# A change to a kernel

A Trainium2 kernel in raw Bass. Each change is traced through the code before it is run; then its result is given, and at the end why.

## The inputs

From the reference program:

~~~python
kernel_name = 'mk_perceiver_d2_seqx_r4_e5e5e0'
~~~

The reference program's inputs, by name, type and shape:

~~~text
x: float32 [32, 64, 256]
ctx_512: float32 [32, 256, 128]
L0_xattn_Wq: float32 [256, 256]
L0_xattn_Wkv: float32 [512, 128]
L0_xattn_Wo: float32 [256, 256]
L0_attn_w_attn: float32 [256, 768]
L0_attn_b_attn: float32 [768]
L0_attn_w_proj: float32 [256, 256]
L0_attn_b_proj: float32 [256]
L0_ffn_w_gate: float32 [1024, 256]
L0_ffn_w_up: float32 [1024, 256]
L0_ffn_w_down: float32 [256, 1024]
L1_xattn_Wq: float32 [256, 256]
L1_xattn_bq: float32 [256]
L1_xattn_Wk: float32 [128, 256]
L1_xattn_bk: float32 [256]
L1_xattn_Wv: float32 [128, 256]
L1_xattn_bv: float32 [256]
L1_attn_W: float32 [768, 256]
L1_attn_b: float32 [768]
L1_ffn_gate_w: float32 [32, 256]
L1_ffn_gate_bias: float32 [32]
L1_ffn_expert_gate: float32 [32, 128, 256]
L1_ffn_expert_up: float32 [32, 128, 256]
L1_ffn_expert_down: float32 [32, 256, 128]
L1_ffn_shared_gate: float32 [256, 256]
L1_ffn_shared_up: float32 [256, 256]
L1_ffn_shared_down: float32 [256, 256]
~~~

## The kernel

This version passes the check below. Parts that the changes do not touch are left out, as marked.

~~~python
import concourse.bass as bass
from concourse import mybir
from contextlib import ExitStack
F32 = mybir.dt.float32
F32R = mybir.dt.float32r
BF16 = mybir.dt.bfloat16
ALU = mybir.AluOpType
ACT = mybir.ActivationFunctionType
AX = mybir.AxisListType
P = 128
BATCH, SEQ, DIM = 32, 64, 256
CTX, CDIM = 256, 128
HEADS = 16
HD = DIM // HEADS
TOK = BATCH * SEQ
NPAIR = TOK // P
HALF = 2
INNER = 1024
# ... lines 19 to 22 left out
SCALE = float(HD) ** -0.5
NEG = -1e30
GIVEN = {}
def given(s):
    return GIVEN.get(s.name, 0)
def known(i, low):
    return isinstance(i, int) and i < low
# ... lines 30 to 38 left out
    return isinstance(i, int) and i == NPAIR - 1
def upto(n, most):
    return min(n, most) if isinstance(n, int) else n
MAIN, TAIL, PART = "main", "tail", "part"
def long_pipeline(eng, body, first=None, finish=None, once=None):
    if first:
        yield from first()
    else:
        body(-1, 1, True, False, False, False, 1)
# ... lines 48 to 56 stand in the diff
    if finish:
        yield from finish()
        return
    body(NPAIR - 1, 1, False, True, True, True, 0)
    yield TAIL
    body(NPAIR, 0, False, False, True, True, 0)
    body(NPAIR + 1, 1, False, False, False, True, 0)
def routed_pipeline(eng, body, first=None):
    if first:
        yield from first()
    else:
# ... lines 68 to 94 left out
def build(nc, io, out):
    with ExitStack() as ctx:
# ... lines 97 to 105 left out
        ps = ctx.enter_context(nc.psum_tensor("ps", [P, 8, 512], F32))
# ... lines 107 to 110 left out
        causal = sb("causal", [P, SEQ])
        ones = sb("ones", [P, P])
# ... lines 113 to 124 left out
        wq3 = [sb("wq3g", [P, 2, INNER], BF16), sb("wq3u", [P, 2, INNER], BF16), sb("wq3d", [P, 8, DIM], BF16)]
        wsc = sb("wsc", [P, 3]); wrs = sb("wrs", [P, 3])
# ... lines 127 to 129 left out
        s_half = sem("s_half")
        s_w1 = sem("s_w1")
        s_xdone = sem("s_xdone", 1, "vector")
# ... lines 133 to 149 left out
        const_loads = [
            (oddmask, io["c_oddmask"]), (wo1, cin(io["wo1"])), (ones, io["c_ones"]), (headmask, io["c_headmask"]),
# ... lines 152 to 163 left out
        def ln_dve(eng, n, i, u, between=None):
            b = NPAIR * n
            if n == 0:
                if known(i, 2):
                    eng.wait_ge(s_x0, 16)
                elif known(i, 4):
# ... lines 170 to 172 left out
            else:
                eng.wait_ge(s_xdone, given(s_xdone) + b - NPAIR + i + 1)
# ... lines 175 to 180 left out
        def ln_dve2(eng, n, i, u, reader=None, _=0):
            b = NPAIR * n
            eng.wait_ge(ln_rs, b + i + 1)
            if reader is None:
                eng.wait_ge(ln_T, given(ln_T) + lnt[n] + i - 1)
            eng.tensor_scalar(h[:, u, :], X[:, i, :], lnmv[:, u, 0:1], lnrs[:, u, :],
                              ALU.subtract, ALU.mult).then_inc(ln_h, 1)
# ... lines 188 to 200 left out
        def ln_act(eng, n, i, u, bank, readers=None):
# ... lines 202 to 205 left out
        Vs = sb("Vs", [P, 2, HEADS // 2, 2, 2 * HD + 2])
# ... lines 207 to 245 left out
def self_buffers(sb):
    HP = HEADS // 4
    return dict(
        Qs=sb("Qs25", [P, 2, HALF, P]), KT=sb("KT25", [P, 2, HALF, P]), Kbd=sb("Kbd25", [P, 2, HALF, 2, 4 * SEQ]),
        Sm=sb("Sm25", [P, 2, 8 * SEQ]), Pr=sb("Pr25", [P, 2, 8 * SEQ]), PT=sb("PT25", [P, 2, HP, P]),
# ... lines 251 to 253 left out
def cross_heads(nc, ctx, env):
    g = env
    sb, sem, ps, X, io = g["sb"], g["sem"], g["ps"], g["X"], g["io"]
    ident, oddmask, hT = g["ident"], g["oddmask"], g["hT"]
    ln_dve, ln_dve2, ln_pool, ln_pe, ln_act, transpose2 = (g[k] for k in (
        "ln_dve", "ln_dve2", "ln_pool", "ln_pe", "ln_act", "transpose2"))
    ln_hT, s_xdone = g["ln_hT"], g["s_xdone"]
    wq, wkv, wo = g["wq1"], g["wkv1"], g["wo1"]
    NS, NP, NG, OW = 8, 4, 4, 2 * HD
    KEYS = 2 * CTX
    cx = sb("cx", [P, 2, KEYS])
    cxh = sb("cxh", [P, 2, KEYS], F32R); cxl = sb("cxl", [P, 2, KEYS], F32R)
    wkvh = sb("wkvh", [P, 2 * DIM], F32R); wkvl = sb("wkvl", [P, 2 * DIM], F32R)
    Qs = sb("Qs", [P, 2, HALF, P])
    Qbd = sb("Qbd", [P, 2, HALF, 2, 2, SEQ])
# ... lines 269 to 277 left out
    raw3 = [sb("raw3g", [P, 2, INNER]), sb("raw3u", [P, 2, INNER]), sb("raw3d", [P, 8, DIM])]
    QW = 2 * INNER // NPAIR
    rounded = sb("rounded3", [P, 3, QW]); magic = sb("magic", [P, 1])
    absw = sb("absw3", [P, 2 * INNER]); part = sb("part3", [P, 3])
    wq3, wsc, wrs, ones = g["wq3"], g["wsc"], g["wrs"], g["ones"]
    TB, OB, FB, FA = 4, 5, 6, 7
    c_ld = [sem("c_ld0"), sem("c_ld1")]
    c_w = sem("c_w"); c_cxh = sem("c_cxh"); c_cxl = sem("c_cxl"); c_one = sem("c_one")
    c_q = sem("c_q"); c_qe = sem("c_qe"); c_qbd = sem("c_qbd")
    c_k = sem("c_k"); c_ke = sem("c_ke"); c_v = sem("c_v"); c_ve = sem("c_ve")
# ... lines 288 to 291 left out
    q_ld = sem("q_ld"); q_part = sem("q_part"); q_sum = sem("q_sum"); q_sc = sem("q_sc"); q_rs = sem("q_rs")
    q_m = sem("q_m"); q_r = sem("q_r"); q_c = sem("q_c"); s_q3 = sem("s_q3")
    s_const, s_half, s_w1, s_x = g["s_const"], g["s_half"], g["s_w1"], g["s_x"]
# ... lines 295 to 300 left out
    def sync(sp):
        ctxT = io["ctxT"].rearrange("p (n c) -> p n c", c=KEYS)
        def load(i, u):
            reach(sp, c_cxl, i - 1)
# ... lines 305 to 326 left out
    def tensor(eng):
        g["give"](eng, "tensor")
        def scores(i, u, half):
# ... lines 330 to 334 left out
            for b in range(2):
                for p in range(NP):
                    rows = slice(32 * p, 32 * p + 32)
# ... lines 338 to 351 left out
        def mix(i, u, g):
            if g == 0:
                reach(eng, c_on, i)
                eng.wait_ge(c_ve, 2 * i + 2)
                if known(i, 1):
                    eng.wait_ge(c_one, 2)
            eng.wait_ge(c_te, NS * i + 2 * g + 2)
            for b in range(2):
                for kt in range(2):
                    for m in range(4):
                        k, e = 2 * g + m // 2, m % 2
                        ins = eng.matmul(ps[32 * m:32 * m + 32, OB, (2 * g + b) * SEQ:(2 * g + b + 1) * SEQ],
                                         V[:, u, 2 * b + kt, 4 * g + m, :],
                                         PT[:, k % 4, b, kt, SEQ * e:SEQ * (e + 1)],
                                         start=(kt == 0), stop=(kt == 1), tile_position=(0, 32 * m))
            ins.then_inc(c_pv, 1)
        def mixed(i):
            eng.wait_ge(c_os, i + 1)
            for g in range(NG):
                ins = eng.transpose(ps[:, OB, g * P:(g + 1) * P], OS[:, g * P:(g + 1) * P], ident[:, :])
            ins.then_inc(c_ot, 1)
        def normed(i, u):
            if known(i, 1):
                eng.wait_ge(g["s_ident"], 16)
            reach(eng, c_qe, i)
            reach(eng, s_xdone, given(s_xdone) + i - 2)
            ln_pe(eng, 0, i, u, FB)
        def qproj(i, u):
            eng.wait_ge(ln_hT, i + 1)
            if known(i, 1):
                eng.wait_ge(g["s_wq"], 16)
            for m in range(HALF):
                for c in range(2):
                    ins = eng.matmul(ps[:, FB, m * P:(m + 1) * P], wq[:, c, m * P:(m + 1) * P],
                                     hT[:, u, c, :], start=(c == 0), stop=(c == 1))
            ins.then_inc(c_q, 1)
        def kproj(i, u, m):
            if m == 0:
                eng.wait_ge(c_cxl, i + 1)
                reach(eng, c_ke, 2 * i)
                if known(i, 1):
                    eng.wait_ge(c_w, 2)
            else:
                eng.wait_ge(c_ve, 2 * i + 2)
            w = slice(m * P, (m + 1) * P)
            eng.matmul(ps[:, FA, :], wkvh[:, w], cxh[:, u, :], start=True, stop=False)
            eng.matmul(ps[:, FA, :], wkvh[:, w], cxl[:, u, :], start=False, stop=False)
            eng.matmul(ps[:, FA, :], wkvl[:, w], cxh[:, u, :], start=False, stop=True).then_inc(c_k, 1)
        def vproj(i, u, m):
# ... lines 401 to 404 left out
            for t in range(2):
                out, c = ps[:, FA, t * DIM:(t + 1) * DIM], slice((2 * m + t) * P, (2 * m + t + 1) * P)
                eng.matmul(out, cxh[:, u, c], wkvh[:, DIM:2 * DIM], start=True, stop=False)
                eng.matmul(out, cxl[:, u, c], wkvh[:, DIM:2 * DIM], start=False, stop=False)
                ins = eng.matmul(out, cxh[:, u, c], wkvl[:, DIM:2 * DIM], start=False, stop=True)
            ins.then_inc(c_v, 1)
        def tail2(t, u):
            eng.wait_ge(c_on, t + 1)
            eng.wait_ge(c_qe, upto(t + 3, NPAIR))
            transpose2(eng, ps[:, FB, :], On[:, u, :]).then_inc(c_t2, 1)
        def tail3(t, u):
            eng.wait_ge(c_t2e, t + 1)
            if known(t, 1):
                eng.wait_ge(s_const, all_consts)
            for c in range(HALF):
                ins = eng.matmul(ps[:, FB, 0:DIM], OnT[:, u, c, :], wo[:, c, :],
                                 start=(c == 0), stop=(c == 1))
            ins.then_inc(c_wo, 1)
# ... lines 423 to 430 stand in the diff
                vproj(0, 0, 1)
                kproj(0, 0, 1)
                return
            if tail:
                mix(i - 1, v, 2)
                turn(i - 1, 7)
            if front:
                normed(i + 1, v)
                kproj(i + 1, v, 0)
            if mid:
                turn(i, 0)
            if tail:
# ... lines 443 to 447 left out
            if tail:
# ... lines 449 to 461 left out
            if tail:
# ... lines 463 to 465 left out
            if front:
                kproj(i + 1, v, 1)
            if tail:
# ... lines 469 to 473 left out
        def finish():
# ... lines 475 to 493 left out
            yield PART
            mix(i, u, 2)
            turn(i, 7)
            yield PART
            mix(i, u, 3)
            mixed(i)
            yield PART
            tail2(i, u)
# ... lines 502 to 510 stand in the diff
        def first_lows():
            eng.wait_ge(c_w, 1)
            eng.tensor_tensor(wkvl[:, :], wkv[:, :], wkvh[:, :].bitcast(F32), ALU.subtract).then_inc(c_w, 1)
        def rowmax(i, k):
            eng.wait_ge(c_s, NS * i + k + 1)
            eng.tensor_reduce(mx[:, k % NP, :], ps[:, k % NP, :].rearrange("p (a n) -> p a n", a=2),
                              AX.X, ALU.max, negate=True).then_inc(c_max, 1)
        def turned(i, k):
# ... lines 519 to 522 left out
        def denominators(t):
            eng.wait_ge(c_ot, t + 1)
            reach(eng, c_on, t)
            eng.reciprocal(rden[:, :].unsqueeze(2), O[:, :, HD:HD + 1]).then_inc(c_rd, 1)
        def normalise(t, u):
            eng.wait_ge(c_rd, t + 1)
            reach(eng, c_t2, t - 1)
            eng.tensor_tensor(On[:, u, :].rearrange("p (n d) -> p n d", d=HD), O[:, :, 0:HD],
                              rden[:, :].unsqueeze(2).to_broadcast([P, HEADS, HD]), ALU.mult).then_inc(c_on, 1)
        def add_x(t):
            eng.wait_ge(c_wo, t + 1)
            eng.tensor_tensor(X[:, t, :], ps[:, FB, 0:DIM], X[:, t, :], ALU.add).then_inc(s_xdone, 1)
        def body(i, u, front, mid, tail, late, ld):
            v = 1 - u
# ... lines 537 to 546 stand in the diff
                rowmax(i, 0)
                rowmax(i, 1)
            if tail:
                turned(i - 1, 7)
            if mid:
                rowmax(i, 2)
                rowmax(i, 3)
                turned(i, 0)
            if further(i):
                ln_dve(eng, 0, i + 2, u)
            elif leading(i):
# ... lines 558 to 560 left out
            if tail:
# ... lines 562 to 572 left out
            if further(i):
                ln_dve2(eng, 0, i + 2, u)
            elif leading(i):
                ln_dve2(eng, 1, 0, u)
            if tail:
                add_x(i - 1)
            if leading(i):
                eng.wait_ge(s_w1, 16 * len(g["late_loads"]))
                for n in (2, 5):
                    eng.tensor_scalar(g["bqs"][n][:, :], g["bqk"][n][:, 0:2], SCALE, None, ALU.mult).then_inc(s_bq, 1)
        def finish():
# ... lines 584 to 602 left out
            yield TAIL
            add_x(i - 1)
            turned(i, 6)
            yield PART
            turned(i, 7)
            yield PART
            denominators(i)
            normalise(i, u)
            yield PART
# ... lines 612 to 629 stand in the diff
        def exps(i, k):
            eng.wait_ge(c_max, NS * i + k + 1)
            reach(eng, c_t, NS * i + k - 3)
            for b in range(2):
                ins = eng.activation(Pr[:, k % NP, b, :], ps[:, k % NP, b * CTX:(b + 1) * CTX], ACT.Exp,
                                     bias=mx[:, k % NP, b:b + 1])
            ins.then_inc(c_exp, 1)
        def q_out(i, u):
            eng.wait_ge(c_q, i + 1)
            reach(eng, c_qbd, i - 1)
            eng.activation(Qs[:, u, :, :], ps[:, FB, 0:DIM], ACT.Copy, scale=SCALE).then_inc(c_qe, 1)
        def k_out(i, u, m):
            eng.wait_ge(c_k, 2 * i + m + 1)
            reach(eng, c_s, NS * (i - 1))
            eng.activation(KT[:, u, m, :], ps[:, FA, :], ACT.Copy).then_inc(c_ke, 1)
        def cx_high(i, u, ld):
            eng.wait_ge(c_ld[u], 16 * ld)
            reach(eng, c_k, 2 * (i - 1))
            eng.activation(cxh[:, u, :], cx[:, u, :], ACT.Copy).then_inc(c_cxh, 1)
        def v_out(i, u, m):
            eng.wait_ge(c_v, 2 * i + m + 1)
            reach(eng, c_pv, NG * (i - 1))
            eng.activation(V[:, u, 2 * m:2 * m + 2, :, 0:HD],
                           ps[:, FA, :].rearrange("p (t n d) -> p t n d", t=2, d=HD),
# ... lines 654 to 658 left out
        def ot_out(t, u):
            eng.wait_ge(c_t2, t + 1)
            reach(eng, c_wo, t - 1)
            eng.activation(OnT[:, u, :, :], ps[:, FB, 0:DIM], ACT.Copy).then_inc(c_t2e, 1)
        def weight_part(n):
            eng.wait_ge(q_ld, 48)
            if n:
                eng.wait_ge(q_part, n)
            eng.activation(absw[:, :], raw3[n][:, :, :].rearrange("p c n -> p (c n)"), ACT.Abs,
                           accum_out=part[:, n:n + 1]).then_inc(q_part, 1)
        def body(i, u, front, mid, tail, late, ld):
            v = 1 - u
            if opening(i):
                cx_high(0, 0, 1)
                ln_act(eng, 0, 0, 0, FB)
# ... lines 674 to 681 left out
                exps(i, 0)
                exps(i, 1)
            if front:
                ln_act(eng, 0, i + 1, v, FB)
                k_out(i + 1, v, 0)
            if tail:
                o_out(i - 1)
            if mid:
# ... lines 690 to 705 stand in the diff
            if front:
                v_out(i + 1, v, 1)
            if tail:
# ... lines 709 to 720 stand in the diff
            exps(i, 1)
            o_out(i - 1)
            exps(i, 2)
            exps(i, 3)
            yield TAIL
            exps(i, 4)
            exps(i, 5)
            ot_out(i - 1, v)
# ... lines 729 to 736 left out
        eng.activation(wkvh[:, :], wkv[:, :], ACT.Copy).then_inc(c_w, 1)
        yield from long_pipeline(eng, body, finish=finish)
    def gpsimd(eng):
        g["give"](eng, "gpsimd")
        eng.memset(V[:, :, :, :, HD:HD + 1].rearrange("p u t n c -> p (u t n c)"), 1.0).then_inc(c_one, 1)
        eng.memset(V[:, :, :, :, HD + 1:OW].rearrange("p u t n c -> p (u t n) c"), 0.0).then_inc(c_one, 1)
        eng.memset(magic[:, :], ROUND).then_inc(q_m, 1)
        def cx_low(i, u):
            eng.wait_ge(c_cxh, i + 1)
            eng.tensor_tensor(cxl[:, u, :], cx[:, u, :], cxh[:, u, :].bitcast(F32),
                              ALU.subtract).then_inc(c_cxl, 1)
        def spread(i, u):
            eng.wait_ge(c_qe, i + 1)
            if known(i, 1):
                eng.wait_ge(s_const, all_consts)
            reach(eng, c_s, NS * (i - 1))
            eng.tensor_tensor(
                Qbd[:, u, :, :, :, :].rearrange("p h b e q -> p (h b) e q"),
                Qs[:, u, :, :].rearrange("p h (b q) -> p (h b) q", q=SEQ).unsqueeze(2)
                .to_broadcast([P, 2 * HALF, 2, SEQ]),
                oddmask[:, :].unsqueeze(1).unsqueeze(3).to_broadcast([P, 2 * HALF, 2, SEQ]),
                ALU.mult).then_inc(c_qbd, 1)
        def quantise(t):
            at = bass.ds(QW * t, QW) if not isinstance(t, int) else slice(QW * t, QW * (t + 1))
            flat = [w[:, :, :].rearrange("p c n -> p (c n)") for w in raw3]
            out = [w[:, :, :].rearrange("p c n -> p (c n)") for w in wq3]
            if known(t, 1):
                eng.wait_ge(q_rs, 1)
                eng.wait_ge(q_m, 1)
            else:
                eng.wait_ge(s_q3, 3 * t)
            eng.nop(nofuse=True)
            for n in range(3):
                eng.tensor_tensor(rounded[:, n, :], flat[n][:, at], wrs[:, n:n + 1].to_broadcast([P, QW]),
                                  ALU.mult).then_inc(q_r, 1)
            eng.wait_ge(q_r, 4 * t + 3)
            eng.nop(nofuse=True)
            eng.tensor_scalar(rounded[:, :, :], rounded[:, :, :], 1.0, -1.0, ALU.min,
                              ALU.max).then_inc(q_r, 1)
            eng.wait_ge(q_r, 4 * t + 4)
            eng.nop(nofuse=True)
            eng.tensor_scalar(rounded[:, :, :], rounded[:, :, :], ROUND, None, ALU.add).then_inc(q_c, 1)
            eng.wait_ge(q_c, t + 1)
            for n in range(3):
                eng.tensor_tensor(out[n][:, at], rounded[:, n, :], magic[:, :].to_broadcast([P, QW]),
                                  ALU.subtract).then_inc(s_q3, 1)
        def body(i, u, front, mid, tail, late, ld):
            v = 1 - u
            if opening(i):
                eng.wait_ge(s_half, 2)
                ln_pool(eng, 0, 0, 0)
                ln_pool(eng, 0, 1, 1)
                spread(0, 0)
                eng.wait_ge(c_cxl, 1)
                cx_low(1, 1)
                return
            if front:
                spread(i + 1, v)
            if further(i):
                cx_low(i + 2, u)
# ... lines 797 to 803 stand in the diff
                quantise(t)
            yield TAIL
        yield from long_pipeline(eng, body, finish=finish)
    return {"sync": sync, "tensor": tensor, "vector": vector, "scalar": scalar, "gpsimd": gpsimd}
def self_heads(nc, ctx, env, layer):
    g = env
    sb, sem, ps, X = g["sb"], g["sem"], g["ps"], g["X"]
    ident, headmask, causal, hT = g["ident"], g["headmask"], g["causal"], g["hT"]
    ln_dve, ln_dve2, ln_pool, ln_pe, ln_act, transpose2 = (g[k] for k in (
        "ln_dve", "ln_dve2", "ln_pool", "ln_pe", "ln_act", "transpose2"))
    ln_hT, s_xdone = g["ln_hT"], g["s_xdone"]
# ... lines 815 to 825 left out
    V = g["Vs"]
    x_st, x_mv, x_eps, x_rs = (g["x_" + k] for k in ("st", "mv", "eps", "rs"))
    SB = [0, 1]
    FV, FH, TB, OB, FB, FQ = 2, 3, 4, 5, 6, 7
    F0 = FQ if proj else FH
    OW = 2 * HD + 2
    s_w1, late = g["s_w1"], 16 * len(g["late_loads"])
# ... lines 833 to 840 left out
    def given(s):
        return past.get(s.name, GIVEN.get(s.name, 0))
# ... lines 843 to 850 left out
    def tensor(eng):
        g["give"](eng, "tensor")
        def first():
            if layer == 2:
                eng.wait_ge(s_w1, late)
# ... lines 856 to 879 left out
        def settled(eng):
            if layer == 2:
                eng.wait_ge(g["c_te"], 8 * NPAIR)
                eng.wait_ge(g["c_on"], NPAIR)
                eng.wait_ge(s_xdone, given(s_xdone) + NPAIR)
# ... lines 885 to 887 left out
        def scores(i, u, k):
# ... lines 889 to 893 left out
            for b in range(2):
                for r in range(2):
                    rows = slice(64 * r, 64 * r + 64)
                    ins = eng.matmul(ps[SEQ * b:SEQ * (b + 1), SB[r], 0:4 * SEQ],
                                     Qs[rows, u, k, SEQ * b:SEQ * (b + 1)], Kbd[rows, u, k, b, :],
                                     start=True, stop=True, tile_position=(64 * r, SEQ * b))
# ... lines 900 to 906 left out
        def pv(i, u, k):
# ... lines 908 to 911 left out
            for j in range(HP):
                n = HP * k + j
                for b in range(2):
                    q = slice(SEQ * b, SEQ * (b + 1))
                    ins = eng.matmul(ps[q, OB, OW * n:OW * (n + 1)], PT[:, k, j, q], V[:, u, n, b, :],
                                     start=True, stop=True, tile_position=(0, SEQ * b))
# ... lines 918 to 932 left out
        def tail2(t, u):
            eng.wait_ge(a_on, given(a_on) + t + 1)
            transpose2(eng, ps[:, FB, :], On[:, u, :]).then_inc(a_t2, 1)
        def tail3(t, u):
            eng.wait_ge(a_t2e, given(a_t2e) + t + 1)
            eng.wait_ge(s_xdone, given(s_xdone) + base + t)
            for c in range(HALF):
                ins = eng.matmul(ps[:, FB, DIM:2 * DIM], OnT[:, u, c, :], wproj[:, c, :],
                                 start=(c == 0), stop=(c == 1))
            ins.then_inc(a_wo, 1)
        def body(i, u, front, mid, tail, late, ld):
            v = 1 - u
            if mid and not known(i, 1):
# ... lines 946 to 948 left out
            if tail:
                turn(i - 1, v, 1)
            if known(i, 1):
                settled(eng)
            if front and not known(i, 1):
                qkproj(i + 1, v)
            if tail:
# ... lines 956 to 964 left out
            if tail and proj:
# ... lines 966 to 976 left out
            if tail and proj:
# ... lines 978 to 1001 left out
    def vector(eng):
        g["give"](eng, "vector")
        eng.wait_ge(s_w1, late)
        def mask(i, k):
            eng.wait_ge(a_s, given(a_s) + 2 * i + k + 1)
            eng.wait_ge(a_exp, given(a_exp) + 2 * (i - 1) + k + 1)
            S = Sm[:, k, :].rearrange("p (h n) -> p h n", n=SEQ)
            eng.tensor_tensor(Sm[:, k, :].rearrange("p (r h n) -> p r h n", r=2, n=SEQ),
                              ps[:, SB[0]:SB[0] + 2, 0:4 * SEQ].rearrange(
                                  "p r (h n) -> p r h n", n=SEQ),
                              causal[:, :].unsqueeze(1).unsqueeze(1).to_broadcast([P, 2, 4, SEQ]),
# ... lines 1013 to 1015 left out
        def v_out(i, u):
            eng.wait_ge(a_v, given(a_v) + i + 1)
            eng.wait_ge(a_pv, given(a_pv) + 2 * (i - 1))
            for b in range(2):
                r = slice(SEQ * b, SEQ * (b + 1))
                for e in range(2):
                    eng.tensor_tensor(
                        V[SEQ * e:SEQ * (e + 1), u, :, b, HD * e:HD * (e + 1)],
                        ps[r, FV, 0:DIM].rearrange("p (n e d) -> p n e d", e=2, d=HD)[:, :, e, :],
                        bv[r, :].rearrange("p (n e d) -> p n e d", e=2, d=HD)[:, :, e, :],
                        ALU.add).then_inc(a_ve, 1)
        def normalise(t, u):
# ... lines 1028 to 1030 left out
            eng.reciprocal(rden[:, :].rearrange("p (n e) -> p n e", e=2), O[:, :, 2 * HD:OW]).then_inc(a_rd, 1)
# ... lines 1032 to 1034 left out
            else:
                eng.wait_ge(s_xdone, given(s_xdone) + base + t - 1)
            eng.tensor_tensor(
                On[:, u, :].rearrange("p (n e d) -> p n e d", e=2, d=HD),
                O[:, :, 0:2 * HD].rearrange("p n (e d) -> p n e d", d=HD),
                rden[:, :].rearrange("p (n e) -> p n e", e=2).unsqueeze(3).to_broadcast([P, 8, 2, HD]),
                ALU.mult).then_inc(a_on, 1)
        def add_x(t, u):
            if proj:
                eng.wait_ge(a_wo, given(a_wo) + t + 1)
                eng.wait_ge(a_xb, given(a_xb) + t + 1)
                eng.tensor_tensor(X[:, t, :], ps[:, FB, DIM:2 * DIM], xb[:, u, :],
                                  ALU.add).then_inc(s_xdone, 1)
            else:
                eng.wait_ge(a_on, given(a_on) + t + 1)
                eng.tensor_tensor(X[:, t, :], On[:, u, :], X[:, t, :], ALU.add).then_inc(s_xdone, 1)
        def next_stats(t, u):
            eng.wait_ge(s_xdone, given(s_xdone) + base + t + 1)
# ... lines 1053 to 1059 left out
        def body(i, u, front, mid, tail, late, ld):
            v = 1 - u
            if late:
                add_x(i - 2, u)
            if mid and not known(i, 1):
                mask(i, 0)
            if late and not proj:
                next_stats(i - 2, u)
            if further(i):
                ln_dve(eng, L, i + 2, u)
            elif leading(i) and proj:
                ln_dve(eng, L + 1, 0, u)
            elif leading(i):
                g["first_low"](eng, 0)
            if tail:
                normalise(i - 1, v)
            if late and not proj:
                next_mean(i - 2, u)
            if further(i) and proj:
                ln_dve2(eng, L, i + 2, u)
            elif leading(i) and proj:
                ln_dve2(eng, L + 1, 0, u)
            if mid:
                mask(i, 1)
            if further(i) and not proj:
                ln_dve2(eng, L, i + 2, u)
            if closing(i) and not proj:
                g["first_low"](eng, 1)
            if front:
                v_out(i + 1, v)
            if not proj:
                g["route"]["row"](eng, i - 2, u, nmv[:, u, 0:1])
        def first():
            ln_dve(eng, L, 1, 1)
            yield PART
            ln_dve2(eng, L, 1, 1)
# ... lines 1096 to 1119 left out
    def scalar(eng):
# ... lines 1121 to 1139 left out
        def ot_out(t, u):
            eng.wait_ge(a_t2, given(a_t2) + t + 1)
            eng.wait_ge(a_wo, given(a_wo) + t - 1)
            eng.activation(OnT[:, u, :, :], ps[:, FB, 0:DIM], ACT.Copy).then_inc(a_t2e, 1)
        def body(i, u, front, mid, tail, late, ld):
            v = 1 - u
            if tail:
                turned(i - 1, 1)
            if not proj and isinstance(i, int) and i >= NPAIR - 2:
                g["first_high"](eng, i - NPAIR + 2)
            if closing(i) and not proj:
                g["route"]["scores"](eng, 0)
            if mid:
                exps(i, 0)
            if not proj:
                g["route"]["logits_out"](eng, i - 4)
            if front:
                qk_out(i + 1, v)
            if mid:
                turned(i, 0)
            if tail and proj:
                ot_out(i - 1, v)
            if further(i) and proj:
                ln_act(eng, L, i + 2, u, FH)
            if not proj:
                g["route"]["turned"](eng, i - 3, v)
            if mid:
                exps(i, 1)
            if further(i) and not proj:
                ln_act(eng, L, i + 2, u, FH)
        def first():
            eng.wait_ge(s_w1, late)
# ... lines 1172 to 1194 left out
    def gpsimd(eng):
        g["give"](eng, "gpsimd")
        eng.wait_ge(s_w1, late)
# ... lines 1198 to 1200 left out
        def centre(i, k):
            eng.wait_ge(a_max, given(a_max) + 2 * i + k + 1)
            S = Sm[:, k, :].rearrange("p (h n) -> p h n", n=SEQ)
            eng.tensor_tensor(S, S, mx[:, k, :].unsqueeze(2).to_broadcast([P, 8, SEQ]),
                              ALU.add).then_inc(a_sub, 1)
        def spread(i, u, half):
            eng.wait_ge(a_ke, given(a_ke) + 2 * i + half + 1)
            eng.wait_ge(a_s, given(a_s) + 2 * (i - 1))
            for b in range(2):
                eng.tensor_tensor(
                    Kbd[:, u, half, b, :].rearrange("p (j q) -> p j q", q=SEQ),
                    KT[:, u, half, b * SEQ:(b + 1) * SEQ].unsqueeze(1).to_broadcast([P, 4, SEQ]),
                    mask4[:, :].unsqueeze(2).to_broadcast([P, 4, SEQ]),
                    ALU.mult).then_inc(a_kbd, 1)
        def residual(t, u):
            eng.wait_ge(a_wo, given(a_wo) + t - 1)
            eng.wait_ge(s_xdone, given(s_xdone) + base + t - 1)
# ... lines 1218 to 1224 left out
        def body(i, u, front, mid, tail, late, ld):
            v = 1 - u
            if tail and proj:
                residual(i - 1, v)
            if mid:
                centre(i, 0)
            if further(i):
                ln_pool(eng, L, i + 2, u)
            elif leading(i) and proj:
                ln_pool(eng, L + 1, 0, u)
            if front:
                spread(i + 1, v, 0)
            if late and not proj:
                next_scale(i - 2, u)
            if mid:
                centre(i, 1)
            if front:
                spread(i + 1, v, 1)
            if not proj:
                g["route"]["low"](eng, i - 3, v)
            if not proj and isinstance(i, int) and i == 2:
                g["route"]["presets"](eng)
                g["wb_ones"](eng)
# ... lines 1248 to 1267 left out
def quantised_ffn(nc, ctx, env):
    g = env
    sb, sem, ps, X = g["sb"], g["sem"], g["ps"], g["X"]
    ln_dve, ln_dve2, ln_pool = g["ln_dve"], g["ln_dve2"], g["ln_pool"]
    ln_h, s_xdone, h, ident = g["ln_h"], g["s_xdone"], g["h"], g["ident"]
    wg, wu, wd = g["wq3"]
    wsc = g["wsc"]
# ... lines 1275 to 1279 left out
    sg = sb("sg3", [P, 2, INNER]); a = sb("a3", [P, 2, INNER]); ar = sb("ar3", [P, 2, INNER])
# ... lines 1281 to 1283 left out
    XT, OB, AT = 7, 6, 4
# ... lines 1285 to 1312 left out
    def tensor(eng):
        g["give"](eng, "tensor")
        def xt(i, u):
            if known(i, 1):
# ... lines 1317 to 1322 left out
        def gate(i, u, q):
            if known(i, 1) and q == 0:
                eng.wait_ge(g["a_m"], 2 + 2 * NPAIR)
            elif known(i, 1):
# ... lines 1327 to 1341 left out
        def at(t, u):
            if known(t, 1):
# ... lines 1344 to 1350 left out
        def down(t, u):
            if known(t, 1):
                eng.wait_ge(s_xdone, given(s_xdone) + base)
# ... lines 1354 to 1358 left out
        def body(i, u):
            v = 1 - u
            front, tail = within(i, -1, last - 1), within(i, 1, last + 1)
            if isinstance(i, int) and i == 0:
                eng.wait_ge(g["a_te"], 2 + 2 * NPAIR)
                eng.wait_ge(g["a_on"], NPAIR)
                g["turn_weights"](eng, AT)
            if front:
                xt(i + 1, v)
                gate(i + 1, v, 0)
            if tail:
                at(i - 1, v)
            if front:
                up(i + 1, v, 0)
                gate(i + 1, v, 1)
                up(i + 1, v, 1)
            if within(i, 1, last):
                down(i - 1, v)
            elif isinstance(i, int) and i == last + 2:
                down(last, u)
            if isinstance(i, int) and i == 0:
                g["weight_product"](eng, AT)
# ... lines 1381 to 1389 left out
    def vector(eng):
# ... lines 1391 to 1401 left out
        def scale_both(i, u):
            c = slice(0 if within(i, 0, last) else 1, 2 if within(i, -2, last - 2) else 1)
# ... lines 1404 to 1408 left out
            eng.tensor_scalar(ac[:, u, c], am[:, u, c], 1e-5, 1.0 / 127.0, ALU.max, ALU.mult).then_inc(f_ac, 1)
# ... lines 1410 to 1413 left out
        def mul(i, u, q):
            eng.wait_ge(f_sg, 2 * i + q + 1)
            eng.wait_ge(f_u, 2 if known(i, 1) else 2 * i + q + 1)
            eng.wait_ge(f_dq, i + 1)
            reach(eng, f_ar, i - 1)
            eng.scalar_tensor_tensor(out=a[:, u, q * 512:(q + 1) * 512], in0=ps[:, UB[q], :],
                                     scalar=dq[:, u, 1:2], in1=sg[:, u, q * 512:(q + 1) * 512],
                                     op0=ALU.mult, op1=ALU.mult).then_inc(f_a, 1)
        def body(i, u):
            v = 1 - u
            if within(i, 0, last):
                mul(i, u, 0)
                mul(i, u, 1)
                inner_max(i, u)
            if within(i, -1, last - 2):
                reach(eng, f_r, i + 1)
                ln_dve2(eng, L, i + 2, u, f_r)
            elif isinstance(i, int) and i == last - 1:
                eng.wait_ge(f_r, i + 1)
                ln_dve2(eng, L + 1, 0, u, f_r)
            if within(i, -2, last - 2):
                row_max(i + 2, u)
            if within(i, -2, last):
                scale_both(i, u)
            if within(i, -2, last - 3):
                ln_dve(eng, L, i + 3, v)
            elif isinstance(i, int) and i == last - 2:
                ln_dve(eng, L + 1, 0, v)
        def first():
# ... lines 1443 to 1446 left out
            ln_dve2(eng, L, 1, 1, f_r)
# ... lines 1448 to 1451 left out
    def scalar(eng):
        g["give"](eng, "scalar")
        eng.wait_ge(f_rnd, 2)
        def silu(i, u, q):
            eng.wait_ge(f_g, 2 if known(i, 1) else 2 * i + q + 1)
# ... lines 1457 to 1473 left out
        def scaled(t, u):
            eng.wait_ge(f_o, t + 1)
            eng.wait_ge(f_dq2, t + 1)
            if not known(t, 2):
                eng.wait_ge(s_xdone, given(s_xdone) + base + t - 1)
            eng.activation(y[:, u, :], ps[:, OB, 0:DIM], ACT.Copy, scale=dq2[:, u, :]).then_inc(f_y, 1)
        def body(i, u):
            v = 1 - u
            if within(i, -1, last - 1):
                xt_out(i + 1, v)
            if isinstance(i, int) and i == 0:
                g["turned_weights"](eng, AT)
            if within(i, 2, last + 2):
                scaled(i - 2, u)
            if within(i, -1, last - 1):
                silu(i + 1, v, 0)
            if within(i, 1, last + 1):
                at_out(i - 1, v)
            if within(i, -1, last - 1):
                silu(i + 1, v, 1)
            if within(i, 0, last):
                round2(i, u)
            if isinstance(i, int) and i == 0:
                g["weight_product_out"](eng, AT)
# ... lines 1498 to 1504 left out
    def gpsimd(eng):
        g["give"](eng, "gpsimd")
        def round1(i, u):
# ... lines 1508 to 1510 left out
            eng.tensor_scalar(r[:, u, :], h[:, u, :], sc[:, u, 1:2], ROUND, ALU.mult, ALU.add).then_inc(f_r, 1)
        def scales(i, u):
# ... lines 1513 to 1515 left out
            eng.tensor_scalar(dq[:, u, :], wsc[:, :], ac[:, u, 1:2], None, ALU.mult).then_inc(f_dq, 1)
        def scale2(i, u):
            eng.wait_ge(f_ac, i + 3)
            reach(eng, f_y, i - 1)
            eng.tensor_tensor(dq2[:, u, :], wsc[:, 2:3], ac[:, u, 0:1], ALU.mult).then_inc(f_dq2, 1)
        def add_x(t, u):
            eng.wait_ge(f_y, t + 1)
            eng.tensor_tensor(X[:, t, :], X[:, t, :], y[:, u, :], ALU.add).then_inc(s_xdone, 1)
        def body(i, u):
            v = 1 - u
            if within(i, -1, last - 2):
                ln_pool(eng, L, i + 2, u)
            elif isinstance(i, int) and i == last - 1:
                ln_pool(eng, L + 1, 0, u)
            if within(i, 2, last + 2):
                add_x(i - 2, u)
            if within(i, 0, last):
                scale2(i, u)
            if within(i, -2, last - 2):
                round1(i + 2, u)
                scales(i + 2, u)
# ... lines 1537 to 1546 left out
def cross_single(nc, ctx, env):
    g = env
    sb, sem, ps, X, io = g["sb"], g["sem"], g["ps"], g["X"], g["io"]
    ident, hT, h = g["ident"], g["hT"], g["h"]
    ln_dve, ln_dve2, ln_pool, ln_pe, ln_act = (g[k] for k in ("ln_dve", "ln_dve2", "ln_pool", "ln_pe", "ln_act"))
    ln_hT, s_xdone = g["ln_hT"], g["s_xdone"]
# ... lines 1553 to 1568 left out
    SB, LB, QB, TB, UB, OB, CB = [0, 1], 2, 3, 4, 5, 6, 7
# ... lines 1570 to 1631 left out
    def sync(sp):
        ctxT = io["ctxT"].rearrange("p (n c) -> p n c", c=2 * CTX)
        sp.wait_ge(s_xdone, given(s_xdone) + 2 * NPAIR)
# ... lines 1635 to 1640 left out
    def tensor(eng):
        g["give"](eng, "tensor")
        def normed(i, u):
            if known(i, 1):
# ... lines 1645 to 1647 left out
        def qproj(i, u):
            if known(i, 1):
# ... lines 1650 to 1664 left out
        def turn(i, u):
            if known(i, 1):
# ... lines 1667 to 1672 left out
        def keys(i, r):
            if known(i, 1):
# ... lines 1675 to 1688 left out
        def vproj(i, u):
            eng.wait_ge(d_ue, i + 1)
            reach(eng, s_xdone, given(s_xdone) + base + i)
            eng.matmul(ps[:, OB, 0:DIM], UT[:, u, :], wv[:, :], start=True, stop=True).then_inc(d_o, 1)
        def body(i, r, ld):
            u = r % 2
            if within(i, 0, last):
                scores(i, u, r, ld)
            if within(i, 2, last + 2):
                mix(i - 2, u)
            if within(i, -2, last - 2):
                normed(i + 2, u)
            if within(i, -1, last - 1):
                qproj(i + 1, 1 - u)
            if within(i, 0, last):
                keys(i, r)
            if within(i, 1, last + 1):
                turn(i - 1, 1 - u)
            if within(i, 2, last + 2):
                vproj(i - 2, u)
# ... lines 1709 to 1723 left out
    def vector(eng):
        g["give"](eng, "vector")
        def key_bias(i, u, r):
            if known(i, 1):
# ... lines 1728 to 1730 left out
            eng.scalar_tensor_tensor(out=hk[:, :], in0=g["h"][:, u, :], scalar=1.0, in1=kvrow[:, :], op0=ALU.mult,
                                     op1=ALU.mult, accum_out=hkv[:, r, :]).then_inc(d_hk, 1)
# ... lines 1733 to 1743 left out
        def add_x(i, u, r):
# ... lines 1745 to 1747 left out
            eng.scalar_tensor_tensor(out=X[:, i, :], in0=ps[:, OB, 0:DIM], scalar=rd[:, r, :],
                                     in1=xb[:, u, :], op0=ALU.mult, op1=ALU.add).then_inc(s_xdone, 1)
        def body(i, r, ld):
            u = r % 2
            if within(i, 0, last):
                rowmax(i, u)
            if within(i, 1, last + 1):
                invert(i - 1, 1 - u, (r + 3) % R)
            if within(i, 3, last + 3):
                add_x(i - 3, 1 - u, (r + 1) % R)
            if isinstance(i, int) and i == -3:
                key_bias(0, 0, 0)
            if within(i, -2, last - 3):
                ln_dve2(eng, L, i + 3, 1 - u)
                key_bias(i + 3, 1 - u, (r + 3) % R)
            elif isinstance(i, int) and i == last - 2:
                ln_dve2(eng, L + 1, 0, 1 - u)
            if within(i, -3, last - 4):
                ln_dve(eng, L, i + 4, u)
            elif isinstance(i, int) and i == last - 3:
                ln_dve(eng, L + 1, 0, u)
            if within(i, 0, last):
                keys_out(i, u)
# ... lines 1771 to 1803 left out
        def body(i, r, ld):
            u = r % 2
            if within(i, 2, last + 2):
                mixed(i - 2, u)
            if within(i, -2, last - 2):
                reach(eng, d_q, i + 1)
                ln_act(eng, L, i + 2, u, LB)
            if within(i, -1, last - 1):
                q_out(i + 1, 1 - u, (r + 1) % R)
            if within(i, 1, last + 1):
                turned(i - 1, 1 - u)
            if within(i, 0, last):
                exps(i, u)
# ... lines 1817 to 1827 left out
    def gpsimd(eng):
# ... lines 1829 to 1836 left out
        def residual(i, u):
            reach(eng, s_xdone, given(s_xdone) + base + i - 1)
            eng.tensor_tensor(xb[:, u, :], X[:, i, :], bv[:, :], ALU.add).then_inc(d_xb, 1)
        def body(i, r, ld):
            u = r % 2
            if within(i, 0, last):
                offset(i, u)
            if within(i, 2, last + 2):
                residual(i - 2, u)
            if within(i, -3, last - 4):
                ln_pool(eng, L, i + 4, u)
            elif isinstance(i, int) and i == last - 3:
                ln_pool(eng, L + 1, 0, u)
# ... lines 1850 to 1858 left out
def router(nc, ctx, env):
    g = env
    sb, sem, ps, X, io = g["sb"], g["sem"], g["ps"], g["X"], g["io"]
# ... lines 1862 to 1892 left out
    def row(eng, t, u, mean):
# ... lines 1894 to 1897 left out
        eng.nop(nofuse=True)
        eng.tensor_scalar(hn[:, u, :], X[:, t, :], mean, rs[:, bass.ds(t, 1)],
                          ALU.subtract, ALU.mult).then_inc(r_h, 1)
# ... lines 1901 to 1934 left out
    def scores(eng, half):
        eng.wait_ge(r_lt, given(r_lt) + HP * (half + 1))
        T = slice(half * HP, (half + 1) * HP)
# ... lines 1938 to 1950 left out
    def routing(eng, half, parts):
        T = slice(half * HP, (half + 1) * HP)
# ... lines 1953 to 1965 left out
        if 1 in parts:
# ... lines 1967 to 1974 left out
            step(eng.tensor_tensor(msk[:, T, :].rearrange("p t (a b) -> p (t a) b", b=GE),
                                   choice[:, T, :].rearrange("p t (a b) -> p (t a) b", b=GE),
                                   gsel[:, T, :].rearrange("p t a -> p (t a)").unsqueeze(2)
                                   .to_broadcast([P, HP * NG, GE]), ALU.mult))
# ... lines 1979 to 1985 left out
        if 3 in parts:
            step(eng.tensor_tensor(mr[:, T, :], mr[:, T, :], msk[:, T, :], ALU.not_equal))
            step(eng.tensor_tensor(msk[:, T, :], mr[:, T, :], score[:, T, :], ALU.mult))
# ... lines 1989 to 1991 left out
            step(eng.tensor_scalar(tot[:, T, :], tot[:, T, :], 2.5, None, ALU.mult))
            eng.tensor_tensor(W[:, T, :], msk[:, T, :],
                              tot[:, T, :].to_broadcast([P, HP, EXPERTS]), ALU.mult).then_inc(r_w, 1)
# ... lines 1995 to 1997 left out
def experts(nc, ctx, env):
    g = env
    sb, sem, ps, X, io, out = g["sb"], g["sem"], g["ps"], g["X"], g["io"], g["out"]
# ... lines 2001 to 2011 left out
    GB, UB, OB = [0, 1], [2, 3], [[5, 7], [4, 6]]
    GU, DN = slice(0, 512), slice(512, 768)
# ... lines 2014 to 2027 left out
    def weight(n):
        return n if known(n, 2) else n - 2
# ... lines 2030 to 2044 left out
    def high_gu(eng, c, u, ld):
        eng.wait_ge(m_ld[u], 16 * ld)
        if not known(c, 2):
# ... lines 2048 to 2056 left out
    def products(eng, n, u, tt, s, part):
# ... lines 2058 to 2060 left out
        if known(n, 3) and n != 1:
            ready(eng, 8 * s + 4 * tt + 4)
        cols = slice(2 * UT * s + UT * tt, 2 * UT * s + UT * (tt + 1))
        bank, at, free, done = ((GB[tt], 0, m_sg, m_g), (UB[tt], 256, m_a, m_u))[part]
        eng.wait_ge(free, given(free) + 2 * (n - 1) + tt + 1)
        for c in range(HALF):
            w = slice(at + c * P, at + (c + 1) * P)
# ... lines 2068 to 2081 left out
    def sync(sp):
        sp.wait_ge(g["s_xdone"], given(g["s_xdone"]) + 4 * NPAIR)
# ... lines 2084 to 2120 left out
    def tensor(eng):
        def half_up(n, u, tt, s, part):
            products(eng, n, u, tt, s, part)
# ... lines 2124 to 2126 left out
        def down(n, u, tt):
# ... lines 2128 to 2134 left out
            for m in range(0 if known(n, 4) else 2):
                w = slice(512 + m * P, 512 + (m + 1) * P)
# ... lines 2137 to 2140 left out
            for j in range(4 if known(n, 4) else 0):
                w = slice(j * P, (j + 1) * P)
# ... lines 2143 to 2229 left out
    def scalar(eng):
        def high_d(c, u):
            if not known(c, 2):
# ... lines 2233 to 2246 left out
        def body(n, u, ld):
            high_d(n - 2, u)
            silu(n, 0)
            if not (isinstance(n, int) and n == N - 1):
                high_gu(eng, n - 1, 1 - u, ld if u == 0 else ld + 1)
            if isinstance(n, int) and n == 4:
                route["scores"](eng, 1)
            high_a(n, 0)
            if isinstance(n, int) and n == NE + 2:
                summed(n, 0)
            silu(n, 1)
            if isinstance(n, int) and n == 8:
                route["weights_out"](eng, 1, GB[1])
            high_a(n, 1)
            if isinstance(n, int) and n == NE + 2:
                summed(n, 1)
            if isinstance(n, int) and n == NE + 3:
                eng.wait_ge(m_y, 24)
                eng.dma_start(rows(0, 8), X[:, 0:8, :]).then_inc(m_out, 16)
# ... lines 2266 to 2300 left out
    def vector(eng):
# ... lines 2302 to 2305 left out
        def mul(n, tt):
# ... lines 2307 to 2310 left out
            eng.tensor_tensor(a[:, tt, :], sw[:, tt, :], ps[:, UB[tt], :], ALU.mult).then_inc(m_a, 1)
# ... lines 2312 to 2330 left out
        def body(n, u, ld):
            fixed = n if isinstance(n, int) else 0
            low_d(n - 2, u)
            mul(n, 0)
            if fixed != N - 1:
                low_gu(eng, n - 1, 1 - u)
            low_a(n, 0)
            if fixed == 4:
                add(fixed, 0)
            if fixed == NE + 2:
                summed(fixed, 0)
            if fixed == NE + 3:
                add(NE + 2, 1)
            if fixed in (5, 6, 7):
                route["routing"](eng, 1, [fixed - 5])
            mul(n, 1)
            low_a(n, 1)
            if fixed == 4:
                add(fixed, 1)
            if fixed == NE + 2:
                summed(fixed, 1)
                add(fixed, 0)
            if fixed == 7:
                route["routing"](eng, 1, [3])
# ... lines 2355 to 2395 left out
    def gpsimd(eng):
        def weighted(n, u, tt):
            eng.wait_ge(m_sg, given(m_sg) + 2 * n + tt + 1)
            eng.wait_ge(m_a, given(m_a) + 2 * (n - 1) + tt + 1)
            eng.tensor_tensor(sw[:, tt, :], sg[:, tt, :], wb[:, u, tt * UT:(tt + 1) * UT],
                              ALU.mult).then_inc(m_sw, 1)
        def body(n, u, ld):
            eng.wait_ge(m_wb[u], 16 * (ld - 1))
            weighted(n, u, 0)
            weighted(n, u, 1)
# ... lines 2406 to 2422 left out
def layout(inputs):
# ... lines 2424 to 2429 left out
    q = c % SEQ
    def part(name, at):
# ... lines 2432 to 2436 left out
    ew = np.concatenate([part("shared", slice(0, EDIM)), part("shared", slice(EDIM, 2 * EDIM)),
                         part("expert", None)], axis=0)
    arrays = {
# ... lines 2440 to 2453 left out
        "c_headmask": (c[:, None] // HD == np.arange(8)[None]).astype(f),
        "c_oddmask": ((c[:, None] // HD) % 2 == np.arange(2)[None]).astype(f),
        "c_causal": np.where(np.arange(SEQ)[None] > q[:, None], NEG, 0.0).astype(f),
        "c_ones": np.ones((P, P), f),
    }
    return {k: np.ascontiguousarray(v) for k, v in arrays.items()}
def kernel(**inputs):
# ... lines 2461 to 2469 left out
    return r.results[0]["out"].reshape(BATCH, SEQ, DIM)
~~~

## The check

Each version is built for the chip and then run in the instruction-level simulator with its race detector on. The run must end, and the outputs must be finite and agree with the reference within bounds. A version can fail by a data race, a semaphore race, a deadlock, NaN or inf, wrong values, a read of memory that it has not written, or a refusal by the build. The simulator fills memory that was never written with NaN and refuses most reads of bytes that still belong to an earlier tile. The race detector takes semaphore waits and drains, with what follows from them, as order. Queue order serves between TensorE's matmuls and transposes, except in the row-tile case below; on another engine it does not order a compute instruction's write after an earlier compute instruction's read, whatever the distance. It also counts as data races, when nothing orders them, two engines on one PSUM bank and 32-partition quadrant, reads included; two matmuls from different row tiles of one tiling mode into one bank and quadrant; and two Pool instructions in which different Q7 cores both read or both write the same 16 partitions, the cores being counted from each operand's start partition. A wait on an engine's compute instruction covers its earlier compute instructions. Most reads of SBUF or PSUM bytes last written under another tensor's name are refused, padding included.

## Change 1, to the kernel above

~~~diff
--- before.py
+++ after.py
@@ -48,9 +48,9 @@
     yield MAIN
     body(0, 0, True, True, False, False, 1)
     body(1, 1, True, True, True, False, 2)
-    if once:
-        once()
     for j in range((NPAIR - 4) // 2):
+        if once and j == 2:
+            once()
         body(2 * j + 2, 0, True, True, True, True, j + 2)
         body(2 * j + 3, 1, True, True, True, True, j + 3)
     body(NPAIR - 2, 0, True, True, True, True, NPAIR // 2)
@@ -423,8 +423,15 @@
         def body(i, u, front, mid, tail, late, ld):
             v = 1 - u
             if opening(i):
+                k0 = slice(0, P)
+                eng.wait_ge(c_w, 1)
+                eng.wait_ge(c_cxh, 1)
+                eng.matmul(ps[:, FA, :], wkvh[:, k0], cxh[:, 0, :], start=True, stop=False)
+                eng.wait_ge(c_w, 2)
+                eng.matmul(ps[:, FA, :], wkvl[:, k0], cxh[:, 0, :], start=False, stop=False)
                 normed(0, 0)
-                kproj(0, 0, 0)
+                eng.wait_ge(c_cxl, 1)
+                eng.matmul(ps[:, FA, :], wkvh[:, k0], cxl[:, 0, :], start=False, stop=True).then_inc(c_k, 1)
                 qproj(0, 0)
                 vproj(0, 0, 0)
                 scores(0, 0, 0)
@@ -502,9 +509,7 @@
             tail3(i, u)
         def weight_sums():
             eng.wait_ge(q_part, 3)
-            eng.wait_ge(s_xdone, given(s_xdone) + 1)
-            eng.matmul(ps[:, FB, 0:3], ones[:, :], part[:, :], start=True, stop=True).then_inc(q_sum, 1)
-            eng.wait_ge(q_sc, 1)
+            eng.matmul(ps[:, FB, DIM:DIM + 3], ones[:, :], part[:, :], start=True, stop=True).then_inc(q_sum, 1)
         yield from long_pipeline(eng, body, finish=finish, once=weight_sums)
     def vector(eng):
         g["give"](eng, "vector")
@@ -537,10 +542,10 @@
             if opening(i):
                 ln_dve(eng, 0, 0, 0)
                 first_lows()
-                ln_dve2(eng, 0, 0, 0)
                 eng.wait_ge(c_cxh, 1)
                 eng.tensor_tensor(cxl[:, 0, :], cx[:, 0, :], cxh[:, 0, :].bitcast(F32),
                                   ALU.subtract).then_inc(c_cxl, 1)
+                ln_dve2(eng, 0, 0, 0)
             if tail:
                 turned(i - 1, 6)
             if mid:
@@ -612,18 +617,18 @@
             add_x(i)
         def weight_scales():
             eng.wait_ge(q_sum, 1)
-            eng.tensor_scalar(wsc[:, :], ps[:, FB, 0:3], 1.0 / (DIM * INNER), 1e-5, ALU.mult,
+            eng.tensor_scalar(wsc[:, :], ps[:, FB, DIM:DIM + 3], 1.0 / (DIM * INNER), 1e-5, ALU.mult,
                               ALU.max).then_inc(q_sc, 1)
             eng.wait_ge(q_sc, 1)
             eng.reciprocal(wrs[:, :], wsc[:, :]).then_inc(q_rs, 1)
-            Vs = g["Vs"]
-            eng.memset(Vs[:, :, :, :, :].rearrange("p u n b c -> p (u n b c)"), 0.0).then_inc(s_half, 1)
-            eng.wait_ge(s_half, 3)
-            for e in range(2):
-                eng.memset(Vs[SEQ * e:SEQ * (e + 1), :, :, :, 2 * HD + e].rearrange("p u n b -> p (u n b)"),
-                           1.0).then_inc(s_half, 1)
         eng.memset(g["mhalf"][:, :], -0.5).then_inc(s_half, 1)
         eng.memset(g["epsc"][:, :], EPS).then_inc(s_half, 1)
+        Vs = g["Vs"]
+        eng.memset(Vs[:, :, :, :, :].rearrange("p u n b c -> p (u n b c)"), 0.0).then_inc(s_half, 1)
+        eng.wait_ge(s_half, 3)
+        for e in range(2):
+            eng.memset(Vs[SEQ * e:SEQ * (e + 1), :, :, :, 2 * HD + e].rearrange("p u n b -> p (u n b)"),
+                       1.0).then_inc(s_half, 1)
         yield from long_pipeline(eng, body, finish=finish, once=weight_scales)
     def scalar(eng):
         g["give"](eng, "scalar")
@@ -690,16 +695,12 @@
                 exps(i, 2)
             if front:
                 v_out(i + 1, v, 0)
-            if tail and known(i, 2):
-                weight_part(0)
             if mid:
                 exps(i, 3)
             if front:
                 q_out(i + 1, v)
             if further(i):
                 cx_high(i + 2, u, ld if u else ld + 1)
-            if tail and known(i, 2):
-                weight_part(1)
             if mid:
                 exps(i, 4)
                 exps(i, 5)
@@ -709,12 +710,12 @@
                 ot_out(i - 1, v)
             if mid:
                 exps(i, 6)
-            if tail and known(i, 2):
-                weight_part(2)
             if mid:
                 exps(i, 7)
             if front:
                 k_out(i + 1, v, 1)
+            if 1 <= i <= 3:
+                weight_part(i - 1)
         def finish():
             i, u, v = NPAIR - 1, 1, 0
             exps(i, 0)
@@ -797,7 +798,10 @@
                 ln_pool(eng, 0, i + 2, u)
             elif leading(i):
                 ln_pool(eng, 1, 0, u)
-            if late:
+            if 5 <= i <= 7:
+                quantise(2 * i - 10)
+                quantise(2 * i - 9)
+            elif i >= 8:
                 quantise(i - 2)
         def finish():
             for t in range(NPAIR - 3, NPAIR):
~~~

### Trace

1. The hunks in order.
- `long_pipeline`: `once()` moves from after `body(1)` to the start of trip `j == 2`, before `body(6)`. Touches `weight_sums` and `weight_scales`.
- Tensor opening: `kproj(0, 0, 0)` becomes three matmuls into bank FA (7) around `normed(0, 0)`; `c_w`, `c_cxh`, `c_cxl`, `c_k`.
- `weight_sums`: output moves to `ps[:, FB, 256:259]` (FB = 6); the waits on `s_xdone` and `q_sc` go.
- Vector opening: `ln_dve2(eng, 0, 0, 0)` moves behind the `cxl` subtract.
- `weight_scales`: reads the new columns; the `Vs` memsets move to the start of the Vector program; `s_half`.
- Scalar body, two hunks: the three `weight_part` calls leave `body(1)`; `weight_part(i - 1)` ends bodies 1 to 3; `q_part`, `absw`, `part`.
- GpSimd body: `quantise` gets a new schedule; `q_rs`, `q_r`, `q_c`, `s_q3`.

2. Loop numbers. NPAIR = 2048/128 = 16, so j runs 0 to 5 and gives bodies 2 to 13. All indices are Python ints, so `1 <= i <= 3` and `5 <= i <= 7` evaluate. At j = 2, `once()` sits between `body(5)` and `body(6)`.

3. Does `quantise` keep its counts? Bodies 5, 6, 7 give t = 0,1; 2,3; 4,5. Bodies 8 to 14 give t = 6 to 12, and `finish` gives 13 to 15. Every t comes once and in order, so `s_q3 >= 3t`, `q_r >= 4t + 3` and `q_c >= t + 1` count as before.

4. Does `quantise(0)` close a cycle? It stands at the end of GpSimd `body(5)` and waits `q_rs >= 1`. Vector increments `q_rs` after its `body(5)`, behind `q_sum`; TensorE increments `q_sum` after its `body(5)`, behind `q_part >= 3`; Scalar reaches that at the end of `body(3)`. GpSimd `body(5)` issues `spread(6)`, `cx_low(7)` and `ln_pool(7)` before `quantise(0)`. TensorE `body(5)` needs `c_cxl >= 7` for `kproj(6)`: `c_cxl` counts `cx_low(i)` as increment i + 1, so this is `cx_low(6)` from GpSimd `body(4)`. The `spread(7)`, `cx_low(8)` and `ln_pool(8)` of GpSimd `body(6)` have index 7 or 8, and bodies up to 5 on the other engines reach index 7 only in `ln_dve`, `ln_dve2` and `cx_high`. `ln_dve2(7)` waits `ln_rs >= 8`, which by name comes from `ln_pool(7)`, issued ahead of the block; that function's lines are left out. The printed waits form no cycle.

5. The opening accumulation in FA. The first matmul has `start=True` and covers all 512 columns; the other two accumulate. `normed(0, 0)` between them is passed bank FB, so bank 7 keeps its written-bits. `c_w >= 1` covers Scalar's `wkvh`, `c_w >= 2` Vector's `wkvl`, `c_cxh >= 1` covers `cxh[:, 0]`, `c_cxl >= 1` covers `cxl[:, 0]`. The three products equal those of `kproj`, and `c_k` still rises once. Vector's earlier `cxl` subtract waits on `cx_high(0, 0, 1)`, first in Scalar's opening, which waits only on the load. These two hunks are sound.

6. The `Vs` memsets. Vector increments `s_half` for `mhalf`, `epsc`, the zero fill, then waits `s_half >= 3` before the ones. GpSimd's `eng.wait_ge(s_half, 2)` is met by the second increment of one engine's in-order stream. The total stays 5.

7. `weight_part`. `if n: eng.wait_ge(q_part, n)` orders each rewrite of `absw` after the previous one, and `q_part >= 3` covers all of `part` before the matmul reads it. Closed by those waits.

8. Is the new matmul ordered after the earlier users of bank FB? It writes `ps[:, FB, 256:259]` on 128 partitions, all four quadrants. The check counts two engines on one bank and quadrant as a race, and the Trainium skill, "PSUM — Partial Sum Buffer", states that disjoint columns of one bank and quadrant collide as well. The last FB write in TensorE `body(5)` is the tail's `tail3(4)`, which increments `c_wo` to 5; its call site lies in left-out lines, but `add_x(i - 1)` under `if tail:` in the Vector body needs it there. Vector `body(5)` ends with `add_x(4)`: `eng.wait_ge(c_wo, t + 1)`, then it reads `ps[:, FB, 0:DIM]` and increments `s_xdone` to given + 5.

9. What does TensorE wait for between `tail3(4)` and `weight_sums`? The function now holds only `eng.wait_ge(q_part, 3)`, met by Scalar's `body(3)`. The printed `s_xdone` wait in the tensor body is `normed`'s `reach(eng, s_xdone, given(s_xdone) + i - 2)`; `normed(6)` asks given + 4, which is `add_x(3)`. The old code had `eng.wait_ge(s_xdone, given(s_xdone) + 1)` after `body(1)`, exactly the `add_x(0)` read, and the diff removes it with no given + 5 in its place. An indirect order would need a signal issued after `add_x(4)`. That read is the last instruction of Vector `body(5)`, and Vector's next act is `eng.wait_ge(q_sum, 1)`, on this very matmul. `kproj(6, v, 1)` waits `c_ve`, from Scalar. `cx_high`, `v_out` and `exps` wait on TensorE or on earlier Vector maxima. So `add_x(4)`'s read of bank 6 and the matmul's write of bank 6 both follow `tail3(4)` and nothing orders them. Lines 469 to 473 of the tensor body are left out; the removed wait shows that the body did not itself cover the tail's `add_x`.

10. The other side: is Vector's read of `ps[:, FB, 256:259]` ordered before the next FB write? The removed `eng.wait_ge(q_sc, 1)` did this. The next write is `normed(7)` in `body(6)`, which waits `s_xdone >= given + 5`, that is `add_x(4)`, issued before `weight_scales`. Earlier in that body `mix(5, v, 2)` waits `c_te >= 8*5 + 4 + 2 = 46` and `turn(5, 7)` runs. If `turned(i, k)` is increment 8i + k + 1, 46 is `turned(5, 5)` from `body(5)`, and `turned(5, 6)` (47) is the first after `weight_scales`. The waits of `turn` are left out, so this side is undecided. Scalar's `ln_act(7)` read follows `normed(7)` and shares that state.

11. Values. `start=True` clears only written-bits in bank 6, and every later FB group begins with its own start. Columns 256:259 are written before the `q_sum` wait releases the read. `wrs` reaches `quantise` behind `q_rs`. No wrong number follows from the printed lines apart from the collision.

12. Weighing. Steps 3 to 7 and 11 close. Step 9 finds a TensorE write and a Vector read on bank 6, same quadrants, with no semaphore chain between them on any schedule, since the detector judges by waits and the only path would pass through `q_sum` itself. Step 10 may add a second conflict slightly later. No deadlock or build refusal comes before `body(5)` ends. The forecast is a PSUM bank conflict between `weight_sums` and `add_x(4)`, reported as a data race.

Verdict before the run: it fails with a data race (chance of passing: 10 in 100).

### Result

The version failed with a data race.

~~~text
PsumBankConflict: PSUM bank conflict (core 0): PE WRITE(ps) and the earlier DVE READ(ps) both use PSUM bank 6, partitions 0-31, and nothing orders them: the earlier instruction is DVE instruction #140 and engine PE is only synchronized with DVE instructions through #138.
Prior Instruction I-7991 : DVE TensorTensor wait:S[c_wo]>=5 out=[dt.float32@X_set+1024:[[4096, 128], [1, 256]]] in=[dt.float32@ps_set+3072:[[4096, 128], [1, 256]], dt.float32@X_set+1024:[[4096, 128], [1, 256]]] op=AluOpType.add  update:S[s_xdone]++1
Current Instruction I-1447 :  PE Matmult wait:S[q_part]>=3 out=[dt.float32@ps_set+3328:[[4096, 128], [1, 3]]] in=[dt.float32@part3_1_set:[[3, 128], [1, 3]], dt.float32@ones_set:[[128, 128], [1, 128]]] start_tensor_calc=True stop_tensor_calc=True tile_size=(128, 128) tile_position=(0, 0)  update:S[q_sum]++1
~~~

## Trying a fix

Step 9 found this: PE's write in `weight_sums` waits only `q_part` >= 3, while DVE #140 is `add_x(4)`, reading bank 6 and raising `s_xdone`. PE is synchronized only through DVE #138. A repair can supply the `s_xdone` wait at given + 5.

~~~diff
--- before.py
+++ after.py
@@ -510,4 +510,5 @@
         def weight_sums():
             eng.wait_ge(q_part, 3)
+            eng.wait_ge(s_xdone, given(s_xdone) + 5)
             eng.matmul(ps[:, FB, DIM:DIM + 3], ones[:, :], part[:, :], start=True, stop=True).then_inc(q_sum, 1)
         yield from long_pipeline(eng, body, finish=finish, once=weight_sums)
~~~

`add_x(4)` raises `s_xdone` to given + 5 before Vector waits `q_sum`, so the new wait orders its read and closes no cycle. The remaining risk is step 10: `normed(7)` may overwrite bank 6 beside the `wsc` read. `turn(5, 7)` likely waits for `turned(5, 6)`, which Vector issues after `weight_scales`, because both use bank TB; that would order it. A pass is likely. Chance of passing: 85 in 100.

The patched version passed the check.

The run confirms that the wait for given + 5 closes the reported conflict. It also reports no conflict between the `wsc` read and `normed(7)`; that `turn(5, 7)` provides this order was a guess at left-out lines, still unconfirmed. The patch cures the fault and keeps every hunk. It gives up letting the matmul, and the TensorE work queued behind it, run beside `add_x(4)`. The patched version was not run on a chip.

## Why change 1 failed

The deciding rule is the check's: two engines on one PSUM bank and quadrant need an order, reads included. The Trainium skill, "PSUM — Partial Sum Buffer", agrees: disjoint columns still collide, raising `PSUM_COLLISION` and giving readers wrong data. A chip would be harmed whenever the two overlap (not run). Before the change, the `s_xdone` wait covered `add_x(0)`, and `eng.wait_ge(q_sc, 1)` held later `FB` writes.

The trace in hindsight. Steps 8 and 9 decided it and hold. Step 8 inferred the call site of `tail3(4)`. Step 9 argued from the removed wait that the left-out tensor lines cover nothing; that does not follow, since a removed wait may have been redundant, but the message confirms that they held no covering wait. Step 9 also left out that `cx_high` waits for its load on `c_ld`, which changes nothing here. Step 4 rested on the left-out `ln_pool`. Step 10 assumed the count of `c_te` and left its second conflict, the `weight_scales` read against the next `normed` write, undecided. The patched version passed without a `q_sc` wait on TensorE, so the check found that side ordered; the printed lines do not show by which wait.

To carry over. When a matmul is moved within a raw Bass pipeline, or its waits are dropped because it now writes other columns of a PSUM bank, recount the semaphore value of the last access by each other engine to that bank and quadrant before it, and find the wait that holds the next write after its result is read. Separate columns of one bank and quadrant do not replace either wait.
